# A change to a kernel

A Trainium2 kernel in raw Bass. Each change is traced through the code before it is run; then its result is given, and at the end why.

## The inputs

From the reference program:

~~~python
kernel_name = 'mk_vit_tower_postln_d1_tok_img768_r4_0dd60a'
~~~

The reference program's inputs, by name, type and shape:

~~~text
x: float32 [64, 224, 224, 3]
L0_tok_W: float32 [768, 192]
L0_tok_b: float32 [192]
L0_tok_class_token: float32 [192]
L0_tok_pos_emb: float32 [197, 192]
L0_attn_w_attn: float32 [192, 576]
L0_attn_b_attn: float32 [576]
L0_attn_w_proj: float32 [192, 192]
L0_attn_b_proj: float32 [192]
L0_ffn_Wg: float32 [192, 8]
L0_ffn_W1: float32 [8, 192, 1024]
L0_ffn_W2: float32 [8, 512, 192]
~~~

## The kernel

This version passes the check below. Parts that the changes do not touch are left out, as marked.

~~~python
from contextlib import ExitStack
import concourse.bass as bass
from concourse import mybir
F32 = mybir.dt.float32
F32R = mybir.dt.float32r
F16 = mybir.dt.float16
BF16 = mybir.dt.bfloat16
I32 = mybir.dt.int32
U32 = mybir.dt.uint32
ALU = mybir.AluOpType
ACT = mybir.ActivationFunctionType
AX = mybir.AxisListType
P = 128
B, T, C = 64, 197, 192
N = B * T
NH, HD = 12, 16
KT = 768 // P
C2 = C - P
CH = C // 2
NPAIR = B // 2
TI = T + 1
TP = 2 * TI
T1 = TI - P
STEPS = NH
NSTEP = NPAIR * STEPS
E, K2 = 8, 2
CX = E + C
# ... lines 28 to 42 left out
TILES = [(im, hf, im * TI + hf * P, T1 if hf else P) for im in range(2) for hf in range(2)]
REAL = [T - P if hf else P for _, hf, _, _ in TILES]
VW1 = CH + NH // 2
# ... lines 46 to 48 left out
PIECES = [
    (0, 3, "MX1", 1), (1, 1, "QK0", 0), (2, 1, "QK1", 1), (3, 4, "PR1", 0), (4, 1, "QK2", 1),
    (6, 2, "MX0", 0), (7, 2, "V0", 1), (8, 2, "V1", 0), (9, 3, "PR0", 1), (9, 4, "RT", 0),
    (10, 2, "V2", 1), (11, 2, "V3", 0),
# ... lines 53 to 58 left out
def uses(bank, stages, before=None):
    names = [n for _, _, n, _ in PIECES]
    upto = names.index(before) if before else len(names)
    return sum(1 for _, st, _, b in PIECES[:upto] if b == bank and st in stages)
def uses_before(i, bank):
    if isinstance(i, int):
        return sum(uses(bank, stages_of(n)) for n in range(i))
    return i * uses(bank, ALL) + (uses_before(FIRST, bank) - FIRST * uses(bank, ALL))
# ... lines 67 to 72 left out
        for par in range(2):
# ... lines 74 to 76 left out
def wait(eng, sem, value):
    if not (isinstance(value, int) and value <= 0):
        eng.wait_ge(sem, value)
class Words:
    def __init__(self, eng, words):
        self.eng, self.words, self.n = eng, words, 0
    def wait(self, *waits):
        for sem, value in waits:
            wait(self.eng, sem, value)
        self.n += 1
        w = self.words
        self.eng.tensor_tensor(w[:, self.n:self.n + 1], w[:, 0:1], w[:, 0:1], ALU.add)
def is_step(n):
    return not isinstance(n, int) or 0 <= n < NSTEP
class Banks:
    def __init__(self, i, stages, full, drained):
        self.i, self.stages, self.full, self.drained = i, stages, full, drained
        self.bank = {name: b for _, _, name, b in PIECES}
    def pieces(self, step):
        return [name for s, st, name, _ in PIECES if s == step and st in self.stages]
    def count(self, name):
        b = self.bank[name]
        return uses_before(self.i, b) + uses(b, self.stages, name)
    def wait_free(self, eng, name):
        wait(eng, self.drained[self.bank[name]], self.count(name))
    def wait_full(self, eng, name):
        wait(eng, self.full[self.bank[name]], self.count(name) + 1)
    def is_drained(self, name):
        return self.drained[self.bank[name]], self.count(name) + 1
    def wait_drained(self, eng, name):
        wait(eng, *self.is_drained(name))
class Chain:
    def __init__(self, eng, sem, base):
        self.eng, self.sem, self.base, self.n = eng, sem, base, 0
    def mark(self, ins):
        self.n += 1
        return ins.then_inc(self.sem, 1)
    def sync(self):
        wait(self.eng, *self.last())
# ... lines 116 to 120 left out
def attention_block(nc, d):
    with ExitStack() as ctx:
        def sb(name, shape, dt):
            return ctx.enter_context(nc.sbuf_tensor(name, shape, dt))
        def sem(name):
# ... lines 126 to 138 stand in the diff
        masks = sb("masks", [P, 4, P], BF16)
        identb, maskb, onesb, lowb = (masks[:, n, :] for n in range(4))
        iota8, kbase = sb("iota8", [P, E], F32), sb("kbase", [P, 4, K2], F32)
        valid, tid = sb("valid", [P, 4], F32), sb("tid", [P, 4], F32)
        half = sb("half", [P, 4], F32)
# ... lines 144 to 153 left out
        q = [sb(f"q{n}", [P, 2, 2, NH // 2, TI], F32R) for n in range(2)]
        k = [sb(f"k{n}", [P, 2, NH // 2, TI], F32R) for n in range(2)]
        vp = [sb(f"vp{n}", [P, KV], F32) for n in range(2)]
        wtok = vp[0][:, 0:KT * 2 * P].rearrange("p (a b) -> p a b", a=KT)
        raw = vp[1][:, 0:2 * WA]
        hres = [sb(f"hres{n}", [P, 4, CX], F32) for n in range(2)]
        rm = [sb(f"rm{n}", [P, 2, P], F32) for n in range(2)]
        nm = [sb(f"nm{n}", [P, TI], F32R) for n in range(2)]
# ... lines 162 to 168 stand in the diff
        pay = [sb(f"pay{n}", [P, 4, C + 4], F32) for n in range(2)]
        top = sb("top", [P, 4, E], F32)
        topi = sb("topi", [P, 4, E], U32)
        idf, rank, over, sl = (sb(n, [P, 4, K2], F32) for n in ("idf", "rank", "over", "sl"))
        slot = [sb(f"slot{n}", [P, 4, K2], I32) for n in range(2)]
# ... lines 174 to 177 left out
        shift = sb("shift", [P, 4], F32)
        dif, ex, den = (sb(n, [P, 4], F32) for n in ("dif", "ex", "den"))
        G = [ctx.enter_context(nc.psum_tensor(f"G{n}", [P, 512], F32)) for n in range(2)]
        Y = ctx.enter_context(nc.psum_tensor("Y", [P, 512], F32))
        EB = ctx.enter_context(nc.psum_tensor("EB", [P, 512], F32))
        S = [ctx.enter_context(nc.psum_tensor(f"S{n}", [P, 512], F32)) for n in range(2)]
        ST = [ctx.enter_context(nc.psum_tensor(f"ST{n}", [P, 512], F32)) for n in range(2)]
        s_w, s_const = sem("weights_loaded"), sem("constants_ready")
        s_whi, s_wsplit, s_set = sem("weights_hi"), sem("weights_split"), sem("buffers_set")
        s_blank, s_clear, s_yclear = sem("blank_ready"), sem("lists_cleared"), sem("results_cleared")
        s_bias, s_qset, s_vset = sem("bias_product"), sem("q_and_k_set"), sem("v_set")
        full = [sem("general0_full"), sem("general1_full")]
        drained = [sem("general0_drained"), sem("general1_drained")]
# ... lines 191 to 198 left out
        s_vc, s_pv = sem("v_copied"), sem("pv_done")
        s_yc, s_rd, s_ym = sem("y_copied"), sem("reciprocal_ready"), sem("y_ready")
        s_rb = [sem("reciprocal_spread0"), sem("reciprocal_spread1")]
        s_d3 = sem("vector_step3")
        s_var, s_rstd = sem("variance_ready"), sem("rstd_ready")
        s_dif, s_ex = sem("gate_difference"), sem("gate_exp")
        s_shift = sem("mean_shift")
        s_x1, s_slot = sem("x1_ready"), sem("slots_ready")
        s_st1 = [sem("x1_stored0"), sem("x1_stored1")]
        s_sc = [sem("rows_scattered0"), sem("rows_scattered1")]
        s_avg, s_wg, s_wpg = sem("gate_average"), sem("gate_centred"), sem("gate_folded")
        loads = [(wpt, "wpt"), (wg, "wg"), (bpc, "bpc"), (bqk, "bqk"), (bv, "bv"), (bp, "bp"), (postab, "pos"),
# ... lines 211 to 215 left out
        def body_at(i):
            return Banks(i, stages_of(i) if isinstance(i, int) else ALL, full, drained)
# ... lines 218 to 224 left out
            return par if back % 2 == 0 else 1 - par
        block = ctx.enter_context(nc.Block())
        @block.sync
        def _(sp):
# ... lines 229 to 235 stand in the diff
            sp.dma_start(x[:], d["xt"][1]).then_inc(s_x, 16)
            def store_qk(g, par, t):
                g.wait_drained(sp, f"QK{t}")
                for n, src in enumerate((qk_hi, qk_lo)):
                    dst = d["qk"][par, n, :, t * P:(t + 1) * P, :].rearrange("m p c -> p m c")
                    sp.dma_start(dst, src[t][:].bitcast(F32).rearrange("p (m c) -> p m c", m=2))\
                        .then_inc(s_qkw[par], 16)
            def spread_q(par, im):
                for b in range(2):
                    for c, hl in enumerate((0, 0, 1)):
                        row = 2 * HD * c + HD * b
                        src = d["qk"][par, hl, im, b * C // 2:(b + 1) * C // 2, :]
                        sp.dma_start(q[par][row:row + HD, im, b].bitcast(F32),
                                     src.rearrange("(p j) c -> p j c", p=HD)).then_inc(s_qkr[im][par], 16)
            def spread_k(par, im):
                for c, hl in enumerate((0, 1, 0)):
                    row = 2 * HD * c
                    src = d["qk"][par, hl, im, C:2 * C, :]
                    sp.dma_start(k[par][row:row + 2 * HD, im].bitcast(F32),
                                 src.rearrange("(p j) c -> p j c", p=2 * HD)).then_inc(s_qkr[im][par], 16)
            def body(i, turn, par, stages):
                g = body_at(i)
                for s in range(STEPS):
                    n = (i - 1) * STEPS + s
# ... lines 260 to 266 stand in the diff
                        sp.wait_ge(s_x1, p + 1)
                        for t, (im, hf, _, _) in enumerate(TILES):
                            sp.dma_start(d["x1"][bass.ds(p * (2 * T) + (im * T + hf * P), REAL[t]), :],
# ... lines 270 to 276 stand in the diff
                    if s == 9 and 1 in stages:
                        wait(sp, s_st, (i - 1) * STEPS)
                        spread_q(par, 1)
                    if s == 10 and 1 in stages:
                        spread_k(par, 1)
            run_bodies(sp, body)
            for par in range(2):
                sp.wait_ge(s_st1[par], NPAIR // 2 * 4 * 16)
        @block.gpsimd
        def _(pool):
# ... lines 287 to 300 left out
                x_rest(0, t)
            def body(i, turn, par, stages):
                for s in range(STEPS):
                    m = (i - 1) * STEPS + (s - LAG)
# ... lines 305 to 310 stand in the diff
                        pool.affine_select(out=p32[b][:, :, 0:P], in_=p32[b][:, :, 0:P],
                                           compare_op=ALU.is_ge, fill=0.0, base=0,
                                           pattern=[[0, 2], [1, P]], channel_multiplier=-1)\
                            .then_inc(s_mask, 1)
                        pool.affine_select(out=p32[b][0:T1, :, TI:TI + T1],
                                           in_=p32[b][0:T1, :, TI:TI + T1],
# ... lines 317 to 325 stand in the diff
                        pool.indirect_dma_start(
                            d["lists"][:, :],
                            bass.IndirectOffsetOnAxis(ap=slot[o][0:REAL[t], t, c:c + 1], axis=0),
                            pay[o][0:REAL[t], t, first:first + ROW], None,
                            bounds_check=NSLOT - 1, oob_is_err=False).then_inc(s_sc[o], 16)
                    if s < KT and "E" in stages:
                        x_rest(i + 1, s)
            run_bodies(pool, body)
            for par in range(2):
                pool.wait_ge(s_sc[par], NPAIR // 2 * 8 * 16)
        @block.scalar
        def _(act):
            act.wait_ge(s_blank, 2)
            act.wait_ge(s_w, 16 * (len(loads) + 3))
            act.activation(wtok_hi[:], wtok, ACT.Copy).then_inc(s_whi, 1)
            act.wait_ge(s_wg, 2)
            act.activation(wa_hi[:].rearrange("p a b -> p (a b)"), raw, ACT.Copy).then_inc(s_whi, 1)
            def x_round(p, t):
                act.activation(x_hi[:, t], x[:, t], ACT.Copy).then_inc(s_xhi, 1)
# ... lines 345 to 347 left out
            def clear(i, s):
                if isinstance(i, int) and i < 4 and s % 3 == 1:
# ... lines 350 to 352 left out
                    src = blank[:, n % K2].rearrange("p t c -> p (t c)")
                    act.dma_start(dst, repeat(src, SEG // P // TRIES)).then_inc(s_clear, 16)
                if isinstance(i, int) and i in (4, 5) and s % 3 == 1:
# ... lines 356 to 359 left out
            def body(i, turn, par, stages):
                g = body_at(i)
                for s in range(STEPS):
                    m = (i - 1) * STEPS + (s - LAG)
                    if s % 3 == 2 and is_step((i - 1) * STEPS + (s - 1) - LAG_PV):
                        im, j, back = value_step(s - 1)
                        grp = j // 3
                        u = (i - back) * 4 + (im * 2 + grp)
                        wait(act, s_ym, u - 1)
                        act.wait_ge(s_pv, (i - 1) * STEPS + (s - LAG_PV))
                        act.activation(ysb[0:VW1, grp, :], Y[0:VW1, 0:TI], ACT.Copy).then_inc(s_yc, 1)
                    if is_step(m):
                        b = s % 3
                        act.wait_ge(s_st, m + 1)
                        wait(act, s_pv, m - 2)
                        act.activation(p32[b][:, :, 0:TI], ST[0][:, 0:TP].rearrange("p (h c) -> p h c", h=2),
                                       ACT.Exp, scale=SCALE)
                        act.activation(p32[b][0:T1, :, TI:TI + T1],
                                       ST[1][0:T1, 0:2 * T1].rearrange("p (h c) -> p h c", h=2),
                                       ACT.Exp, scale=SCALE).then_inc(s_exp, 1)
                    if s % 3 == 0 and is_step((i - 1) * STEPS + (s - 2) - LAG_PV):
                        im, j, back = value_step(s - 2)
                        grp = j // 3
                        u = (i - back) * 4 + (im * 2 + grp)
                        act.wait_ge(s_rd, u + 1)
                        src = rd[CH:VW1, grp, :].unsqueeze(1).broadcast_to([NH // 2, HD, TI])
                        act.dma_start(rb[:, grp, :], src).then_inc(s_rb[grp], 16)
                    if s == 0 and 1 in stages:
                        if not isinstance(i, int) or i >= 2:
                            body_at(i - 1).wait_drained(act, "V3")
                        for t in range(2):
                            act.wait_ge(s_ed, i * 2 + (t + 1))
                            act.activation((h0_hi, h1)[t][par][:], ht[t][:], ACT.Copy).then_inc(s_hhi, 1)
                    for name in g.pieces(s):
                        src = G[g.bank[name]]
                        if name[:2] == "QK":
                            t = int(name[2:])
                            if t == 0:
                                wait(act, s_qkw[1 - par], (turn + par) * (QW * 16))
                            g.wait_full(act, name)
                            act.activation(qk_hi[t][:], src[:, 0:TP], ACT.Identity,
                                           bias=bqk[:, t:t + 1]).then_inc(s_qkhi, 1)
                        elif name[:2] == "MX":
                            im = int(name[2])
                            g.wait_full(act, name)
                            wait(act, s_nmd[im], (i - 2 if im else i - 1) * 16)
                            act.activation(nm[im][0:NH, :], src[0:NH, 0:TI], ACT.Copy)\
                                .then_inc(drained[g.bank[name]], 1)
# ... lines 408 to 411 left out
                        elif name[0] == "V":
                            t = int(name[1])
                            im, hf, _, rows = TILES[t]
                            g.wait_full(act, name)
                            if t < 2:
                                wait(act, s_pv, (i - 2) * STEPS + 6)
                            else:
                                wait(act, s_pv, (i - 2) * STEPS + 12)
                            dst = bass.AP(vp[im], hf * NH * VW1,
# ... lines 421 to 432 stand in the diff
                        if s == 7:
                            ins.then_inc(s_x1, 1)
                    if s < KT and "E" in stages:
                        if s == 0:
# ... lines 437 to 439 left out
                    if s == 8 and "E" in stages and (not isinstance(i, int) or i + 2 < NPAIR):
# ... lines 441 to 447 left out
        def _(pe):
            pe.wait_ge(s_w, 16 * (len(loads) + 3))
            pe.wait_ge(s_set, SETS)
            for f in range(2):
                mm = pe.matmul(G[0][:, 0:E], share[:], wg[:, f, :], start=(f == 0), stop=(f == 1))
            mm.then_inc(s_avg, 1)
            pe.wait_ge(s_wg, 2)
            for h in range(2):
                for f in range(2):
                    mm = pe.matmul(G[1][0:CH, h * E:(h + 1) * E], wpt[:, f, h * CH:(h + 1) * CH], wgc[:, f, :],
                                   start=(f == 0), stop=(f == 1))
# ... lines 459 to 465 stand in the diff
            pe.wait_ge(s_wsplit, 1)
            def five(out, lhs, rhs):
                for n in range(5):
                    mm = pe.matmul(out, lhs[n], rhs[n], start=(n == 0), stop=(n == 4))
                return mm
            def embed(p, ft, k0):
                if ft == 0:
                    pe.wait_ge(s_xlo, p * KT + (k0 + 2))
                if k0 == 0:
                    wait(pe, s_ed, p * 2 + ft)
                w = slice(ft * P, (ft + 1) * P)
# ... lines 477 to 485 left out
            def turned_scores(im, j, qt, kt):
                rows = slice(0, ROWS_QK + 1)
                pe.matmul(ST[0][:, 0:TP], kt[rows, im, j, 0:P], qt[rows, im, :, j, :],
                          start=True, stop=True)
                return pe.matmul(ST[1][0:T1, 0:2 * T1], kt[rows, im, j, P:TI], qt[rows, im, :, j, P:TI],
                                 start=True, stop=True)
            def scores(im, j, qt, kt):
                rows = slice(0, ROWS_QK)
                for b in range(2):
                    pe.matmul(S[1][0:T1, b * TI:(b + 1) * TI], qt[rows, im, b, j, P:TI],
# ... lines 496 to 499 left out
                own = S[1][0:T1, 0:TP].rearrange("p (h c) -> p h c", h=2)[:, :, P:TI]
                return pe.matmul(own, identb[0:T1, 0:T1], repeat(maskb[0:T1, 0:T1], 2), start=False, stop=True)
            def values(im, j, b):
                for hh in range(2):
# ... lines 504 to 506 left out
                    pe.matmul(Y[0:VW1, 0:TI], v0, p32[b][:, hh, 0:TI],
                              start=(h % 6 == 0), stop=False)
                    mm = pe.matmul(Y[0:VW1, P:TI], v1, p32[b][0:T1, hh, TI:TI + T1],
                                   start=False, stop=(h % 6 == 5))
                return mm
            def body(i, turn, par, stages):
                g = body_at(i)
                for s in range(STEPS):
                    n = (i - 1) * STEPS + s
                    if is_step(n - LAG):
                        im, j, back = score_step(s)
                        pr = parity(par, back)
                        if j == 0:
                            pe.wait_ge(s_nmd[im], (i - back + 1) * 16)
                        wait(pe, s_exp, n - LAG)
# ... lines 522 to 528 stand in the diff
                    if is_step(n - LAG_PV):
                        im, j, back = value_step(s)
                        m = n - LAG_PV
                        if j % 3 == 0:
                            wait(pe, s_yc, (i - back) * 4 + (im * 2 + j // 3))
                        if j == 0:
                            pe.wait_ge(s_vset, 2)
                            pe.wait_ge(s_vc, (i - back) * 4 + (2 * im + 2))
                        pe.wait_ge(s_mask, m * 2 + 2)
                        values(im, j, (s + 1) % 3).then_inc(s_pv, 1)
                    for name in g.pieces(s):
                        b = g.bank[name]
                        if name[:2] == "MX":
# ... lines 542 to 544 left out
                            pe.transpose(G[b][:, 0:P], rm[im][:, 0, :], ident[:])
                            pe.transpose(G[b][:, P:TI], rm[im][0:T1, 1, :], ident[0:T1, 0:T1])\
                                .then_inc(full[b], 1)
                        elif name[:2] == "QK":
# ... lines 549 to 552 left out
                            w = slice(t * P, (t + 1) * P)
                            five(G[b][:, 0:TP],
# ... lines 555 to 558 left out
                        elif name[0] == "V":
                            t, hp = int(name[1]), 1 - par
                            g.wait_free(pe, name)
                            _, _, col, rows = TILES[t]
                            c = slice(col, col + rows)
                            w, v = slice(2 * C, WA), slice(2 * C, 3 * C + E)
                            out, outv = G[b][0:rows, 0:C + CX], G[b][0:rows, 0:CX]
# ... lines 566 to 570 left out
                                .then_inc(full[b], 1)
                        elif name[:2] == "PR":
                            im = int(name[2])
                            pe.wait_ge(s_ym, (i - (3 if im else 2)) * 4 + (2 * im + 2))
                            g.wait_free(pe, name)
# ... lines 576 to 583 stand in the diff
                            pe.wait_ge(s_dif, i - 2)
                            g.wait_free(pe, name)
                            w = 4 * K2 * E
                            pe.matmul(G[b][:, 0:w], onesb, acc[:, 0:4].rearrange("p a b -> p (a b)"),
                                      start=True, stop=False)
                            pe.matmul(G[b][:, 0:w], lowb, ohb[:].rearrange("p a b -> p (a b)"),
                                      start=False, stop=True)
                            pe.matmul(G[b][:, w:w + K2 * E], onesb, acc[:, 4], start=True, stop=True)\
                                .then_inc(full[b], 1)
                    if "E" in stages and s in EMBED:
                        embed(i + 1, *EMBED[s])
            run_bodies(pe, body)
        @block.vector
        def _(dve):
            for n in range(2):
                dve.memset(q[n][:].bitcast(F32), 0.0).then_inc(s_qset, 1)
# ... lines 600 to 605 stand in the diff
            dve.tensor_copy(bps[:], bpc[:].unsqueeze(2).broadcast_to([CH, 2, P])).then_inc(s_const, 1)
            dve.wait_ge(s_avg, 1)
            gates = raw.rearrange("p (a b) -> p a b", a=2)[:, :, 3 * C:3 * C + E]
# ... lines 609 to 615 stand in the diff
            dve.tensor_tensor(wa_lo[:].rearrange("p a b -> p (a b)"), raw,
# ... lines 617 to 623 stand in the diff
            dve.wait_ge(s_vset, 2)
            for n in range(2):
                dve.memset(bass.AP(vp[n], CH, [[KV, P], [6 * VW1, 4], [VW1 + 1, 6]]), 1.0).then_inc(s_vset, 1)
# ... lines 627 to 633 stand in the diff
                dve.scalar_tensor_tensor(
                    out=ht[t][:].rearrange("p (a b) -> p a b", a=2),
                    in0=EB[:, 0:TP].rearrange("p (a b) -> p a b", a=2),
                    scalar=1.0 / 255.0, in1=repeat(addend[:, t], 2),
                    op0=ALU.mult, op1=ALU.add).then_inc(s_ed, 1)
            embedded(0, 0)
            embedded(0, 1)
            def body(i, turn, par, stages):
                g = body_at(i)
                p = i - 3
                ch = Chain(dve, s_d3, p * D3)
                pb = pay[1 - par]
                for s in range(STEPS):
                    n = (i - 1) * STEPS + s
                    if 2 in stages:
                        im, j = s // 6, s % 6
                        if j == 0:
                            if im:
                                wait(dve, s_nmd[1], (i - 2) * 16)
                            else:
                                wait(dve, s_nmd[0], (i - 1) * 16)
# ... lines 655 to 657 left out
                                          AX.X, ALU.max, negate=True)
                        dve.tensor_reduce(rm[im][0:T1, 1, j:j + 7:6],
                                          S[1][0:T1, 0:TP].rearrange("p (h c) -> p h c", h=2),
                                          AX.X, ALU.max, negate=True).then_inc(s_m, 1)
                    if s % 3 == 2 and is_step(n - LAG_PV - 4):
# ... lines 663 to 669 stand in the diff
                        grp = j // 3
                        u = (i - back) * 4 + (im * 2 + grp)
                        wait(dve, s_ym, u - 1)
                        dve.wait_ge(s_yc, u + 1)
                        dve.reciprocal(rd[CH:VW1, grp, :], ysb[CH:VW1, grp, :])\
                            .then_inc(s_rd, 1)
                    if s == 0 and 1 in stages:
# ... lines 677 to 682 left out
                    for name in g.pieces(s):
                        b = g.bank[name]
                        src = G[b]
                        if name[:2] == "QK":
                            t = int(name[2])
                            dve.wait_ge(s_qkhi, i * 3 + (t + 1))
                            dve.scalar_tensor_tensor(
# ... lines 690 to 704 stand in the diff
                                rows = TILES[t][3]
                                ins = dve.tensor_tensor(r[0:rows, t, :],
                                                        src[0:rows, hf * CX:(hf + 1) * CX],
                                                        hr[0:rows, t, :], ALU.add)
                            ins.then_inc(drained[b], 1)
                            if name == "PR1":
                                body_at(i - 1).wait_drained(dve, "PR0")
                                g.wait_drained(dve, "PR1")
                                for t in range(4):
                                    ins = dve.bn_stats(stats[:, t, :], r[:, t, E:])
                                ch.mark(ins)
                                words.wait(ch.last())
                                for t in range(4):
# ... lines 718 to 723 stand in the diff
                            g.wait_full(dve, name)
                            w = 4 * K2 * E
                            ch.mark(dve.tensor_tensor(
                                pos[:], src[:, 0:w].rearrange("p (a b) -> p a b", a=4),
                                repeat(carry[:], 4), ALU.add))
                            ch.sync()
                            dve.tensor_tensor(carry[:], src[:, w:w + K2 * E], carry[:], ALU.add)\
                                .then_inc(drained[b], 1)
                            ch.mark(dve.tensor_tensor(po[:], pos[:], ohb[:], ALU.mult))
                            ch.sync()
                            ch.mark(dve.tensor_reduce(
                                rank[:], po[:].rearrange("p a (b c) -> p a b c", b=K2), AX.X, ALU.add))
                            ch.mark(dve.scalar_tensor_tensor(
                                out=sl[:], in0=idf[:], scalar=float(K2 * SEG), in1=kbase[:],
                                op0=ALU.mult, op1=ALU.add))
                    if s == 6 and 4 in stages:
                        words.wait(ch.last())
                        for t in range(4):
                            ins = dve.max(top[:, t, :], r[:, t, 0:E])
                        ch.mark(ins)
                        words.wait(ch.last())
                        for t in range(4):
                            ins = dve.max_index(topi[:, t, :], top[:, t, :], r[:, t, 0:E])
                        ch.mark(ins)
                    if s == 7 and 4 in stages:
                        ch.sync()
                        ch.mark(dve.tensor_copy(idf[:], topi[:, :, 0:K2]))
                        ch.sync()
                        ch.mark(dve.tensor_tensor(
                            oh[:], iota8[:].unsqueeze(1).unsqueeze(1).broadcast_to([P, 4, K2, E]),
                            idf[:].unsqueeze(3).broadcast_to([P, 4, K2, E]), ALU.is_equal))
                        ch.sync()
                        ch.mark(dve.tensor_tensor(
                            ohb[:], oh[:].rearrange("p a b c -> p a (b c)"),
                            valid[:].unsqueeze(2).broadcast_to([P, 4, K2 * E]), ALU.mult))
                        ch.sync()
                        for t in range(4):
                            ch.mark(dve.tensor_tensor(acc[:, t + 1], acc[:, t], ohb[:, t], ALU.add))
                            ch.sync()
                        ch.mark(dve.tensor_tensor(dif[:], top[:, :, 1], top[:, :, 0], ALU.subtract))
                        ch.sync()
# ... lines 765 to 770 stand in the diff
                        ch.mark(dve.tensor_tensor(sl[:], sl[:], rank[:], ALU.add))
                        ch.sync()
                        ch.mark(dve.tensor_tensor(slot[o][:], sl[:], over[:], ALU.add))
                        dve.wait_ge(s_ex, p + 1)
                        ch.mark(dve.tensor_scalar(den[:], ex[:], 1.0, None, ALU.add))
                        ch.sync()
                        ch.mark(dve.reciprocal(pb[:, :, C + 2], den[:]))
                        ch.mark(dve.tensor_copy(pb[:, :, C + 3], tid[:]))
                        ch.mark(dve.tensor_scalar(pb[:, :, 1], tid[:], float(N), None, ALU.add))
                        ch.sync()
                        ch.mark(dve.tensor_scalar(tid[:], tid[:], float(2 * T), None, ALU.add))
                        dve.tensor_tensor(pb[:, :, 0], ex[:], pb[:, :, C + 2], ALU.mult)\
                            .then_inc(s_slot, 1)
# ... lines 784 to 797 stand in the diff
def expert_block(nc, d):
    CPE = K2 * SEG // TILE3
    NC2 = 2 * CPE
    W1C = 2 * 2 * HID
    with ExitStack() as ctx:
        def sb(name, shape, dt):
            return ctx.enter_context(nc.sbuf_tensor(name, shape, dt))
        def sem(name):
            return ctx.enter_context(nc.semaphore(name))
# ... lines 807 to 812 left out
        rows = [sb(f"rows{n}", [P, 3, ROW], F32) for n in range(2)]
# ... lines 814 to 841 left out
        def weight_piece(j):
            if j < 8:
                w = W1C // 8
                return slice(j * w, (j + 1) * w), (j // 4, slice(j % 4 * w, (j % 4 + 1) * w))
            m = (j - 8) * (HM // 2)
            return slice(W1C + m * C, W1C + (m + HM // 2) * C), slice(m, m + HM // 2)
        def parts(j, e):
            cols, to = weight_piece(j)
            src = raw[e][:, cols]
            if j < 8:
                return src, w1_hi[e][:, to[0], to[1]], w1_lo[e][:, to[0], to[1]]
            return src.rearrange("p (m c) -> p m c", c=C), w2[e][:, to, 0, :], w2[e][:, to, 1, :]
        block = ctx.enter_context(nc.Block())
        @block.sync
        def _(sp):
            sp.dma_start(ident[:], d["ident"]).then_inc(s_id, 16)
            for e in range(2):
                sp.dma_start(raw[e][:], d["wexp"][e]).then_inc(s_raw[e], 16)
            chunk_rows = d["lists"].rearrange("(n p t) c -> n p t c", p=P, t=3)
            with loop(sp, 0, E // 2) as it:
                for cc in range(NC2):
                    if cc < 2:
                        sp.wait_ge(s_split, it * NC2 + cc if cc else it * NC2)
                    else:
                        sp.wait_ge(s_split, it * NC2 + (cc - 1))
                    sp.dma_start(rows[cc % 2][:], chunk_rows[it * NC2 + cc])\
                        .then_inc(s_rows[cc % 2], 16)
                    if cc % CPE == 2:
                        e = cc // CPE
                        sp.wait_ge(s_wlo, it * 20 + 10 * (e + 1))
                        sp.dma_start(raw[e][:], d["wexp"][it * 2 + (e + 2)]).then_inc(s_raw[e], 16)
        @block.gpsimd
        def _(pool):
# ... lines 875 to 878 left out
            for j in range(10):
                src, hi, _ = parts(j, 0)
                pool.tensor_copy(hi, src).then_inc(s_whi, 1)
            def scatter(it, cc, t):
                n = 3 * cc + t
                words.wait((s_yout, it * (3 * NC2) + (n + 1)))
# ... lines 885 to 889 left out
            def columns_twice(it, cc):
                q, (x0, _, _) = cc % 2, layout(cc)
                words.wait((s_rows[q], it * (NC2 // 2 * 16) + 16 * (cc // 2 + 1)),
# ... lines 893 to 896 left out
            with loop(pool, 0, E // 2) as it:
                columns_twice(it, 0)
                for cc in range(NC2):
# ... lines 900 to 904 left out
                    words.wait((s_ug, it * (4 * NC2) + 4 * cc))
                    src, hi, _ = parts(j, e)
                    pool.tensor_copy(hi, src).then_inc(s_whi, 1)
# ... lines 908 to 915 left out
        def _(pe):
# ... lines 917 to 926 left out
            def first(it, cc, m):
# ... lines 928 to 936 left out
                for bank, c in ((GT[m % 2], HID + m * P), (UP[m % 2], m * P)):
                    w = slice(c, c + P)
                    for k, (a, b) in enumerate(((w1_hi[e][:, 0, w], x0_hi[q]), (w1_hi[e][:, 0, w], x0_lo[q]),
                                                (w1_lo[e][:, 0, w], x0_hi[q]), (w1_hi[e][:, 1, w], x1[q]),
                                                (w1_lo[e][:, 1, w], x1[q]))):
                        mm = pe.matmul(bank[:, 0:TILE3], a, b[:], start=(k == 0), stop=(k == 4))
                mm.then_inc(s_ug, 1)
            def second(it, cc, t):
# ... lines 945 to 951 left out
                c = slice(t * P, (t + 1) * P)
# ... lines 953 to 976 left out
        def _(act):
            def rows_hi(it, cc):
                act.wait_ge(s_xt, it * NC2 + (cc + 1))
                act.activation(x0_hi[cc % 2][:], XT[0][:, 0:TILE3], ACT.Copy).then_inc(s_xhi, 1)
                act.activation(x1[cc % 2][:], XT[1][:, 0:TILE3], ACT.Copy).then_inc(s_xhi, 1)
            def y_lo(it, cc, t):
                n = 3 * cc + t
                act.wait_ge(s_y, it * (3 * NC2) + (n + 1))
                act.activation(ylo[n % 2][:], Y[n % 2][:, C:2 * C], ACT.Copy,
                               scale=wt[cc % 4][:, t:t + 1]).then_inc(s_ylo, 1)
            def hidden_hi(it, cc, m):
                act.wait_ge(s_a, it * (4 * NC2) + (4 * cc + m + 1))
                act.activation(a_hi[cc % 2][:, m], a32[m % 2][:], ACT.Copy).then_inc(s_ahi, 1)
# ... lines 990 to 1005 left out
        def _(dve):
            def split_piece(k, j, e):
                dve.wait_ge(s_whi, k)
                src, hi, lo = parts(j, e)
                dve.tensor_tensor(lo, src, hi.bitcast(F32), ALU.subtract).then_inc(s_wlo, 1)
# ... lines 1011 to 1027 left out
            def y_out(it, cc, t):
# ... lines 1029 to 1032 left out
                dve.scalar_tensor_tensor(out=yout[q][:], in0=Y[n % 2][:, 0:C], scalar=wt[cc % 4][:, t:t + 1],
                                         in1=ylo[n % 2][:], op0=ALU.mult, op1=ALU.add).then_inc(s_yout, 1)
# ... lines 1035 to 1038 left out
            with loop(dve, 0, E // 2) as it:
                rows_lo(it, 0)
                for cc in range(NC2):
                    for m in range(HM):
                        dve.wait_ge(s_alo, it * (4 * NC2) + max(4 * cc + m - 1, 0))
                        dve.wait_ge(s_gate, it * (4 * NC2) + (4 * cc + m + 1))
                        dve.tensor_tensor(a32[m % 2][:], UP[m % 2][:, 0:TILE3], gate[m % 2][:], ALU.mult)\
# ... lines 1046 to 1056 left out
def last_block(nc, d, out):
    TPP = 6
    NB = 4
# ... lines 1060 to 1064 left out
    with ExitStack() as ctx:
        def sb(name, shape, dt):
            return ctx.enter_context(nc.sbuf_tensor(name, shape, dt))
        def sem(name):
            return ctx.enter_context(nc.semaphore(name))
# ... lines 1070 to 1072 left out
        mv = [sb(f"t_mv{n}", [P, TPP, 2], F32) for n in range(NB)]
        var, rstd, shift = ([sb(f"t_{name}_{n}", [P, TPP], F32) for n in range(NB)]
                            for name in ("var", "rstd", "shift"))
# ... lines 1076 to 1079 left out
        s_stat, s_mv, s_var, s_rstd = sem("t_stats"), sem("t_mean"), sem("t_variance"), sem("t_rstd")
        s_shift, s_o = sem("t_shift"), sem("t_out_ready")
# ... lines 1082 to 1097 left out
        def _(sp):
            def body(c, turn, q, rows, t):
                wait(sp, s_o, c - (NB - 1))
                for dst, v, ap, f in ((a, x_v, d["x1"], 0), (y0, y0_v, d["y"], 0), (y1, y1_v, d["y"], N)):
                    src = v[c] if rows == P else rest(ap, f)
                    sp.dma_start(dst[q][0:rows, 0:t, :], src).then_inc(s_in[q], 16)
            chunks(sp, body)
        @block.gpsimd
        def _(pool):
# ... lines 1107 to 1109 left out
            def power(c, q, rows, t):
                pool.wait_ge(s_var, c + 1)
                wait(pool, s_o, c - (NB - 1))
                pool.tensor_tensor(rstd[q][0:rows, 0:t], var[q][0:rows, 0:t], half[0:rows, 0:t],
                                   ALU.pow).then_inc(s_rstd, 1)
            def body(c, turn, q, rows, t):
                pool.wait_ge(s_in[q], (turn + 1) * 48)
                pool.tensor_tensor(a[q][0:rows, 0:t], a[q][0:rows, 0:t], y0[q][0:rows, 0:t],
                                   ALU.add).then_inc(s_sum, 1)
                if not isinstance(c, int) or c:
# ... lines 1120 to 1123 left out
        def _(dve):
            words = Words(dve, word_v)
            dve.wait_ge(s_half, 2)
            def turned_mean(c, q, rows, t):
                dve.wait_ge(s_rstd, c + 1)
                dve.scalar_tensor_tensor(out=shift[q][0:rows, 0:t], in0=mv[q][0:rows, 0:t, 0], scalar=-1.0,
                                         in1=rstd[q][0:rows, 0:t], op0=ALU.mult, op1=ALU.mult)\
                    .then_inc(s_shift, 1)
            def body(c, turn, q, rows, t):
                dve.wait_ge(s_sum, c + 1)
                dve.tensor_tensor(a[q][0:rows, 0:t], a[q][0:rows, 0:t], y1[q][0:rows, 0:t],
                                  ALU.add).then_inc(s_all, 1)
# ... lines 1136 to 1139 left out
                if not isinstance(c, int) or c:
                    turned_mean(c - 1, (q - 1) % NB, P, TPP)
                words.wait((s_stat, c + 1), (s_o, c - (NB - 1)))
                for n in range(t):
                    ins = dve.bn_aggr(mv[q][0:rows, n, :], stats[q][0:rows, n, :])
                ins.then_inc(s_mv, 1)
                dve.wait_ge(s_mv, c + 1)
                dve.tensor_scalar(var[q][0:rows, 0:t], mv[q][0:rows, 0:t, 1], EPS, None, ALU.add)\
# ... lines 1148 to 1151 left out
        def _(act):
            def body(c, turn, q, rows, t):
                wait(act, s_st[q], turn * 16)
                act.wait_ge(s_shift, c + 1)
                for n in range(t):
                    ins = act.activation(o[q][0:rows, n, :], a[q][0:rows, n, :], ACT.Identity,
                                         bias=shift[q][0:rows, n:n + 1], scale=rstd[q][0:rows, n:n + 1])
# ... lines 1159 to 1165 left out
def build(nc, d, out):
    d = dict(d)
    d["qk"] = nc.dram_tensor("qk_features", [2, 2, 2, 2 * C, TI], F32).ap()
# ... lines 1169 to 1174 left out
def kernel(x, L0_tok_W, L0_tok_b, L0_tok_class_token, L0_tok_pos_emb, L0_attn_w_attn,
# ... lines 1176 to 1184 left out
    xt = np.zeros((NPAIR, P, KT, 2, TI), f32)
# ... lines 1186 to 1191 left out
    def halves(w):
        return w.reshape(2, CH, -1).transpose(1, 0, 2)
# ... lines 1194 to 1198 left out
    ins["wp"] = halves(np.asarray(L0_attn_w_proj))
    ins["wpt"] = halves(np.asarray(L0_attn_w_proj).T)
    ins["bqk"] = ba[:2 * C].reshape(3, P).T
    ins["bv"] = ba[2 * C:].reshape(2, CH).T
    bp = np.asarray(L0_attn_b_proj)
    ins["bpc"] = bp.reshape(2, CH).T
    ins["bp"] = np.broadcast_to(np.concatenate([np.zeros(E, f32), bp]), (P, CX))
    def image_columns(t):
        full = np.zeros((C, TI), f32)
# ... lines 1208 to 1226 left out
    ins["tid"] = np.stack([im * T + hf * P + n for im, hf, _, _ in TILES], axis=1).astype(f32)
# ... lines 1228 to 1237 left out
~~~

## The check

Each version is built for the chip and then run in the instruction-level simulator with its race detector on. The run must end, and the outputs must be finite and agree with the reference within bounds. A version can fail by a data race, a semaphore race, a deadlock, NaN or inf, wrong values, a read of memory that it has not written, or a refusal by the build. The simulator fills memory that was never written with NaN and refuses most reads of bytes that still belong to an earlier tile.

## Change 1, to the kernel above

~~~diff
--- before.py
+++ after.py
@@ -126,13 +126,13 @@
             return ctx.enter_context(nc.semaphore(name))
         wtok_hi, wtok_lo = (sb(n, [P, KT, 2 * P], F32R) for n in ("wtok_hi", "wtok_lo"))
         wa_hi, wa_lo = sb("wa_hi", [P, 2, WA], F32R), sb("wa_lo", [P, 2, WA], F32R)
-        wp, wpt = sb("wp", [CH, 2, CX], F32), sb("wp_turned", [CH, 2, C], F32)
+        wp, wpt = sb("wp", [CH + 1, 2, CX], F32), sb("wp_turned", [CH, 2, C], F32)
         wg, wgc = sb("wg", [CH, 2, E], F32), sb("wg_centred", [CH, 2, E], F32)
         share, bpc = sb("share", [CH, P], F32), sb("bp_columns", [CH, 2], F32)
         bps = sb("bp_wide", [CH, 2, P], F32)
         bqk, bv = sb("bqk", [P, 3], F32), sb("bv", [CH, 2], F32)
         bvs = sb("bv_columns", [CH, 2, P], F32)
-        bp, bres = sb("bp", [P, CX], F32), sb("bres", [P, CX], F32)
+        bp = sb("bp", [P, CX], F32)
         postab, biastab = sb("postab", [P, 2, TI], F32), sb("biastab", [P, 2, TI], F32)
         addend = sb("addend", [P, 2, TI], F32)
         ident = sb("ident", [P, P], F32)
@@ -162,7 +162,7 @@
         p32 = [sb(f"p32_{n}", [P, 2, TI + T1], F32) for n in range(3)]
         ysb = sb("ysb", [P, 2, TI], F32)
         rd, rb = sb("rd", [P, 2, TI], F32), sb("rb", [CH, 2, TI], F32)
-        y = [sb(f"y{n}", [CH, 2, TI], F32) for n in range(2)]
+        y = [sb(f"y{n}", [CH + 1, 2, TI], F32) for n in range(2)]
         r = sb("r", [P, 4, CX], F32)
         stats, mv = sb("stats", [P, 4, 6], F32), sb("mv", [P, 4, 2], F32)
         rstd = sb("rstd", [P, 4], F32)
@@ -229,7 +229,7 @@
             sp.dma_start(wtok, d["wtok"]).then_inc(s_w, 16)
             sp.dma_start(raw, d["raw"]).then_inc(s_w, 16)
             sp.dma_start(x[:], d["xt"][0]).then_inc(s_x, 16)
-            sp.dma_start(wp[:, :, E:], d["wp"]).then_inc(s_w, 16)
+            sp.dma_start(wp[0:CH, :, E:], d["wp"]).then_inc(s_w, 16)
             for dst, name in loads:
                 sp.dma_start(dst[:], d[name]).then_inc(s_w, 16)
             sp.wait_ge(s_xlo, KT)
@@ -260,7 +260,7 @@
                     if 1 in stages and s in (2, 3, 5):
                         if s == 2:
                             wait(sp, s_s, (i - 1) * STEPS)
-                            sp.wait_ge(s_qset, 3)
+                            sp.wait_ge(s_qset, 5)
                         store_qk(g, par, (2, 3, 5).index(s))
                     if s == 8 and 4 in stages:
                         p, po_ = i - 3, 1 - par
@@ -270,7 +270,7 @@
                                          pay[po_][0:REAL[t], t, 2:2 + C]).then_inc(s_st1[po_], 16)
                     if s == 7 and 1 in stages:
                         wait(sp, s_st, (i - 2) * STEPS + 6)
-                        sp.wait_ge(s_qset, 3)
+                        sp.wait_ge(s_qset, 5)
                         sp.wait_ge(s_qkw[par], (turn + 1) * (QW * 16))
                         spread_q(par, 0)
                         spread_k(par, 0)
@@ -305,6 +305,9 @@
                     if s == 4 and 4 in stages:
                         pool.wait_ge(s_var, i - 2)
                         pool.tensor_tensor(rstd[:], rstd[:], half[:], ALU.pow).then_inc(s_rstd, 1)
+                        pool.wait_ge(s_rstd, i - 2)
+                        wait(pool, s_x1, i - 3)
+                        pool.tensor_tensor(shift[:], mv[:, :, 0], rstd[:], ALU.mult).then_inc(s_shift, 1)
                     if is_step(m):
                         b = s % 3
                         words.wait((s_exp, m + 1))
@@ -317,9 +320,9 @@
                                            compare_op=ALU.is_ge, fill=0.0, base=0,
                                            pattern=[[0, 2], [1, T1]], channel_multiplier=-1)\
                             .then_inc(s_mask, 1)
-                    if s < 8 and 5 in stages:
-                        p, o = i - 4, par
-                        t, c = s // 2, s % 2
+                    if s % 3 != 2 and 5 in stages:
+                        p, o, n = i - 4, par, s // 3 * 2 + s % 3
+                        t, c = n // 2, n % 2
                         if s == 0:
                             words.wait((s_clear, 16 * LISTS), (s_slot, p + 1))
                         first = 2 if c == 0 else 0
@@ -421,12 +424,21 @@
                                           [[KV, rows], [6 * VW1, 2], [VW1 + HD, 6], [1, HD]])
                             act.activation(dst, src[0:rows, 0:C].rearrange("p (g h e) -> p g h e", g=2, h=6),
                                            ACT.Copy).then_inc(s_vc, 1)
+                            if 4 in stages:
+                                g.wait_drained(act, "PR1")
+                            act.activation(hres[1 - par][0:rows, t, :], src[0:rows, C:C + CX], ACT.Copy)\
+                                .then_inc(drained[g.bank[name]], 1)
                         elif name == "RT":
                             act.wait_ge(s_dif, i - 2)
                             act.activation(ex[:], dif[:], ACT.Exp).then_inc(s_ex, 1)
                     if s in (6, 7) and 4 in stages:
                         o = 1 - par
-                        act.wait_ge(s_shift, i - 2)
+                        if s == 6:
+                            act.wait_ge(s_shift, i - 2)
+                            if not isinstance(i, int) or i >= 5:
+                                done = turn - 2 + par
+                                act.wait_ge(s_st1[o], done * 4 * 16)
+                                act.wait_ge(s_sc[o], done * 8 * 16)
                         for t in (0, 1) if s == 6 else (2, 3):
                             ins = act.activation(pay[o][:, t, 2:2 + C], r[:, t, E:], ACT.Identity,
                                                  bias=shift[:, t:t + 1], scale=rstd[:, t:t + 1])
@@ -459,7 +471,7 @@
             mm.then_inc(s_wpg, 1)
             pe.wait_ge(s_const, 4)
             for f in range(2):
-                pe.matmul(G[1][:, 0:CX], bvs[:, f, :], wp[:, f, :], start=(f == 0), stop=False)
+                pe.matmul(G[1][:, 0:CX], bvs[:, f, :], wp[0:CH, f, :], start=(f == 0), stop=False)
             for f in range(2):
                 mm = pe.matmul(G[1][:, 0:E], bps[:, f, :], wgc[:, f, :], start=False, stop=(f == 1))
             mm.then_inc(s_bias, 1)
@@ -522,7 +534,7 @@
                         turned_scores(im, j, q[pr], k[pr]).then_inc(s_st, 1)
                     if 2 in stages:
                         if s % 6 == 0:
-                            pe.wait_ge(s_qset, 3)
+                            pe.wait_ge(s_qset, 5)
                             pe.wait_ge(s_qkr[s // 6][1 - par], (turn + par) * (QR * 16))
                         wait(pe, s_m, n)
                         scores(s // 6, s % 6, q[1 - par], k[1 - par]).then_inc(s_s, 1)
@@ -576,8 +588,9 @@
                             for hf in range(2):
                                 rows, col = T1 if hf else P, hf * P
                                 for f in range(2):
+                                    feat = slice(0, CH + 1 - f)
                                     mm = pe.matmul(G[b][0:rows, hf * CX:(hf + 1) * CX],
-                                                   y[im][:, f, col:col + rows], wp[:, f, :],
+                                                   y[im][feat, f, col:col + rows], wp[feat, f, :],
                                                    start=(f == 0), stop=(f == 1))
                             mm.then_inc(full[b], 1)
                         elif name == "RT":
@@ -600,6 +613,8 @@
             for n in range(2):
                 ins = dve.memset(k[n][ROWS_QK:ROWS_QK + 1].bitcast(F32), 1.0)
             ins.then_inc(s_qset, 1)
+            for n in range(2):
+                dve.memset(y[n][CH:CH + 1, 0, :], 1.0).then_inc(s_qset, 1)
             dve.wait_ge(s_w, 16 * (len(loads) + 3))
             dve.tensor_tensor(addend[:], postab[:], biastab[:], ALU.add).then_inc(s_const, 1)
             dve.tensor_copy(bvs[:], bv[:].unsqueeze(2).broadcast_to([CH, 2, P])).then_inc(s_const, 1)
@@ -609,7 +624,7 @@
             dve.tensor_tensor(gates, gates, repeat(G[0][:, 0:E], 2), ALU.subtract).then_inc(s_wg, 1)
             dve.tensor_tensor(wgc[:], wg[:], repeat(G[0][0:CH, 0:E], 2), ALU.subtract).then_inc(s_wg, 1)
             dve.wait_ge(s_wpg, 1)
-            dve.tensor_copy(wp[:, :, 0:E], G[1][0:CH, 0:2 * E].rearrange("p (a b) -> p a b", a=2))\
+            dve.tensor_copy(wp[0:CH, :, 0:E], G[1][0:CH, 0:2 * E].rearrange("p (a b) -> p a b", a=2))\
                 .then_inc(s_const, 1)
             dve.wait_ge(s_whi, 2)
             dve.tensor_tensor(wtok_lo[:], wtok, wtok_hi[:].bitcast(F32), ALU.subtract)
@@ -617,7 +632,7 @@
                               wa_hi[:].rearrange("p a b -> p (a b)").bitcast(F32), ALU.subtract)\
                 .then_inc(s_wsplit, 1)
             dve.wait_ge(s_bias, 1)
-            dve.tensor_tensor(bres[:], G[1][:, 0:CX], bp[:], ALU.add).then_inc(s_const, 1)
+            dve.tensor_tensor(wp[CH:CH + 1, 0, :], G[1][CH:CH + 1, 0:CX], bp[CH:CH + 1], ALU.add).then_inc(s_const, 1)
             dve.wait_ge(s_wsplit, 1)
             for n in range(2):
                 dve.memset(vp[n][:], 0.0).then_inc(s_vset, 1)
@@ -627,7 +642,7 @@
             dve.wait_ge(s_set, SETS)
             dve.wait_ge(s_const, 5)
             words = Words(dve, word_v)
-            D3 = 24
+            D3 = 25
             def embedded(p, t):
                 dve.wait_ge(s_ef, p * 2 + (t + 1))
                 wait(dve, s_hlo, p * 2)
@@ -663,7 +678,7 @@
                         im, j, back = value_step(s - 4)
                         grp = j // 3
                         dve.wait_ge(s_rb[grp], ((i - back) * 2 + (im + 1)) * 16)
-                        dve.tensor_tensor(y[im][:, grp, :], ysb[0:CH, grp, :], rb[:, grp, :],
+                        dve.tensor_tensor(y[im][0:CH, grp, :], ysb[0:CH, grp, :], rb[:, grp, :],
                                           ALU.mult).then_inc(s_ym, 1)
                     if s % 3 == 2 and is_step(n - LAG_PV - 1):
                         im, j, back = value_step(s - 1)
@@ -690,15 +705,11 @@
                                 out=qk_lo[t][:], in0=src[:, 0:TP], scalar=bqk[:, t:t + 1],
                                 in1=qk_hi[t][:].bitcast(F32), op0=ALU.add, op1=ALU.subtract)\
                                 .then_inc(drained[b], 1)
-                        elif name[0] == "V":
-                            t = int(name[1])
-                            dve.wait_ge(s_vc, (i - 1) * 4 + (t + 1))
-                            rows = TILES[t][3]
-                            dve.tensor_tensor(hres[1 - par][0:rows, t, :], src[0:rows, C:C + CX],
-                                              bres[0:rows, :], ALU.add).then_inc(drained[b], 1)
                         elif name[:2] == "PR":
                             im = int(name[2])
                             hr = hres[1 - par if im else par]
+                            body_at(i - (2 if im else 1)).wait_drained(dve, "V3" if im else "V1")
+                            body_at(i - (2 if im else 1)).wait_drained(dve, "V2" if im else "V0")
                             g.wait_full(dve, name)
                             for hf in range(2):
                                 t = 2 * im + hf
@@ -718,6 +729,7 @@
                                     ins = dve.bn_aggr(mv[:, t, :], stats[:, t, :])
                                 ch.mark(ins)
                                 ch.sync()
+                                ch.mark(dve.tensor_scalar(mv[:, :, 0], mv[:, :, 0], -1.0, None, ALU.mult))
                                 dve.tensor_scalar(rstd[:], mv[:, :, 1], EPS, None, ALU.add)\
                                     .then_inc(s_var, 1)
                         elif name == "RT":
@@ -765,6 +777,10 @@
                         dve.tensor_tensor(dif[:], dif[:], rstd[:], ALU.mult).then_inc(s_dif, 1)
                     if s == 10 and 4 in stages:
                         o = 1 - par
+                        if not isinstance(i, int) or p >= 2:
+                            done = turn - 2 + par
+                            dve.wait_ge(s_st1[o], done * 4 * 16)
+                            dve.wait_ge(s_sc[o], done * 8 * 16)
                         ch.sync()
                         ch.mark(dve.tensor_scalar(over[:], rank[:], float(CAP), FAR,
                                                   ALU.is_ge, ALU.mult))
@@ -784,14 +800,6 @@
                         assert ch.n == D3, ch.n
                     if s == 8 and "E" in stages:
                         embedded(i + 1, 0)
-                    if s == 5 and 4 in stages:
-                        if not isinstance(i, int) or p >= 2:
-                            done = turn - 2 + par
-                            dve.wait_ge(s_st1[1 - par], done * 4 * 16)
-                            dve.wait_ge(s_sc[1 - par], done * 8 * 16)
-                        dve.wait_ge(s_rstd, p + 1)
-                        dve.scalar_tensor_tensor(out=shift[:], in0=mv[:, :, 0], scalar=-1.0, in1=rstd[:],
-                                                 op0=ALU.mult, op1=ALU.mult).then_inc(s_shift, 1)
                 if "E" in stages:
                     embedded(i + 1, 1)
             run_bodies(dve, body)
~~~

### Trace

1. Hunks in order.
- Allocation: `wp` grows to 97 partitions (CH = 96), `bres` goes.
- `y` grows to 97 partitions.
- The load goes to `wp[0:CH, :, E:]`.
- The `s_qset` waits go from 3 to 5 (sync twice, PE once).
- Pool, s == 4: waits on `s_rstd` and `s_x1`, then writes `shift`.
- Pool scatter: steps 0,1,3,4,6,7,9,10.
- ACT: copies `hres` after V, and takes the pay-buffer waits at s == 6.
- PE: the bias product reads `wp[0:CH]`; PR uses 97 rows for f = 0 and 96 for f = 1.
- DVE setup: memsets `y` row 96, writes `wp` row 96.
- DVE body: D3 = 25, V branch removed, PR waits added, `mv` negated, pay waits moved to s == 10, the s == 5 shift block removed.

2. New rows. Row 96 of `wp[:, 0, :]` is written by `dve.tensor_tensor(wp[CH:CH + 1, 0, :], G[1][CH:CH + 1, 0:CX], bp[CH:CH + 1], ALU.add)`, all 200 columns, one PSUM input, every operand starting at partition 96. `G[1]` holds the same row on every partition because `bvs` and `bps` are broadcast along their columns. Row 96 of f = 1 is never written, and `feat = slice(0, CH + 1 - f)` stops at 96 there. DVE does `dve.wait_ge(s_const, 5)` before any `s_ym` increment, and PE's PR waits on `s_ym`, which orders the bias row before its readers.

3. `s_qset`: two for `q`, one for `k`, two for `y`, total 5. The three printed waits say 5. `y` products go to `[0:CH]`, so the ones survive.

4. Does the bias still count once? The old sum was PR + (V part + `bres`); now row 96 of ones times the bias row is added in PR, and `hres` is the plain copy. The sum is the same.

5. `hres` read after write. PR0 in body i handles pair i-2, written by V0/V1 of body i-1; PR1 handles pair i-3, written by V2/V3 of body i-2. The new `wait_drained` calls name those bodies and both banks (V0, V2 in bank 1; V1, V3 in bank 0). Body 3 PR1 looks at body 1, where stage 2 first runs. `clear` handles integer bodies 4 and 5, so a symbolic i - 2 still lands in bodies with all stages, where the linear count holds.

6. `hres` write after read. ACT in body i writes `hres[1 - par]` for pair i-1; the previous owner is pair i-3, read by PR0 in body i-1 and PR1 in body i. `g.wait_drained(act, "PR1")` covers the last, and DVE is FIFO. Bodies 1 and 2 have no previous owner. ACT needs only DVE's s = 3 at its s = 7, so no cycle appears.

7. The removed V branch also carried `dve.wait_ge(s_vc, ...)`. Does `r` lose protection? ACT reads `r` at s = 6 and 7; DVE overwrites tiles 0,1 at PR0, s = 9. PE's PR0 must wait for bank 1, whose prior user V0 is drained by ACT at s = 7, after its s = 6 pieces. In body 33 there is no V, but DVE's `dve.wait_ge(s_yc, u + 1)` at s = 8 meets ACT's Y copy at s = 8. That holds.

8. Scatter and pay. n = s//3*2 + s%3 gives 0..7. ACT waits for `s_st1[o]` and `s_sc[o]` before overwriting `pay[o]`, and DVE repeats it at s = 10 before `slot[o]`. Body i = 5 is p = 2, so the guards agree.

9. Chain count: one `ch.mark` added for the `mv` negation, 24 to 25; the removed shift op was not marked. The `s_var` increment follows the negation on FIFO DVE, so Pool reads negated means.

10. The removed s == 5 block took three waits with it. Two moved. The third was `dve.wait_ge(s_rstd, p + 1)`. Who on DVE still reads `rstd`? At s = 7: `dve.tensor_tensor(dif[:], dif[:], rstd[:], ALU.mult).then_inc(s_dif, 1)`. Its bytes are rewritten in place by `pool.tensor_tensor(rstd[:], rstd[:], half[:], ALU.pow).then_inc(s_rstd, 1)`. The lines before the multiply are `ch.sync()` calls and `words.wait(ch.last())`, all on `s_d3`, which only DVE increments. Pool now waits on `s_rstd`, and DVE does not.

11. Can another path order them? In middle bodies possibly: Pool's masks follow the pow on Pool, PE's `pe.wait_ge(s_mask, m * 2 + 2)` sees them, and a later `s_s` from PE could reach DVE before s = 7. The LAG constants are left out, so this is not relied upon.

12. The last bodies decide. Stage 4 handles pair i-3, so pair 31 runs in body 34; stage 2 ends at body 32. In body 34 there are no scores, no QK, V or MX0 pieces and no embedding. DVE's PR1 at s = 3 waits on PE's PR1 and on old V drains, then issues `s_var`. Pool's pow can start only after `s_var`. DVE goes on through `max`, `max_index` and the s = 7 chain. Any remaining value work comes from earlier score steps: PR1's `s_ym` wait of (34 - 3)*4 + 4 = 128 means all 32*4 results were already produced, so no `s_yc` or `s_rb` wait remains after it. ACT's `s_shift` wait at s = 6 signals `s_x1` only, which DVE does not wait on there.

13. So in body 34 the pow's write and the multiply's read of `rstd` have no order. The architecture page of the Trainium skill says engines run in parallel and meet only through semaphores. DVE may well be slower in practice, since it has many small operations to do first, but that is timing alone. If the read came early, the gate would be scaled by the raw variance.

14. Ranking: the bias row, the `hres` move and the pay waits close on printed lines. The `rstd` read does not; in the tail body it is unordered whatever the unseen lags are. The forecast is a data race on `rstd` between Pool's pow and DVE's `dif` multiply, reported by the race detector; wrong values are a less likely first sign.

Verdict before the run: it fails with a data race (chance of passing: 9 in 100).

### Result

The version failed with a data race.

~~~text
RaceCondition: Single-core race (core 0)
READ(rstd) without proper synchronization with prior op WRITE(rstd) which is Pool instruction #1675, but this READ is only synchronized with Pool instructions through #1670.
Prior Instruction I-1479 :  PL TensorTensor wait:S[variance_ready]>=31 out=[dt.float32@rstd_set:[[4, 128], [1, 4]]] in=[dt.float32@rstd_set:[[4, 128], [1, 4]], dt.float32@half_set:[[4, 128], [1, 4]]] op=AluOpType.pow  update:S[rstd_ready]++1
Current Instruction I-8167 : DVE TensorTensor wait:S[vector_step3]>=763 out=[dt.float32@dif_set:[[4, 128], [1, 4]]] in=[dt.float32@dif_set:[[4, 128], [1, 4]], dt.float32@rstd_set:[[4, 128], [1, 4]]] op=AluOpType.mult  update:S[gate_difference]++1
~~~

## Trying a fix

Step 10 names it. `variance_ready`>=31 belongs to Pool's pow, in body 33 for pair 30; `vector_step3`>=763 = 30*25+13 belongs to DVE's `dif` multiply, one body before step 12's. The multiply needs the dropped `s_rstd` wait at `p + 1`.

~~~diff
--- before.py
+++ after.py
@@ -775,4 +775,5 @@
                         ch.mark(dve.tensor_tensor(dif[:], top[:, :, 1], top[:, :, 0], ALU.subtract))
                         ch.sync()
+                        dve.wait_ge(s_rstd, p + 1)
                         dve.tensor_tensor(dif[:], dif[:], rstd[:], ALU.mult).then_inc(s_dif, 1)
                     if s == 10 and 4 in stages:
~~~

Pool raises `s_rstd` once per pair, so `p + 1` covers this pair's pow. The next pow waits on a later `s_var` from DVE, so its increment is ordered after the new wait. Pool's pow needs nothing that DVE does after s == 3 of the same body for that pair, and DVE waited for it at s == 5 before, so a deadlock is unlikely. `D3` stays 25. A second fault in bodies 33 to 35, hidden until now, is the remaining risk. Chance of passing: 88 in 100.

The patched version passed the check.

The run confirms that one wait before the multiply closes the reported race and that no second fault was hidden in bodies 33 to 35, as far as the checker looks; the patched version was not run on a chip. The patch cures the fault and keeps every part of the change. It gives up only the freedom of DVE to pass Pool's pow at that line. The old place, `s == 5`, would also serve.

## Why change 1 failed

The rule is in the code and in the architecture page of the Trainium skill: engines meet only through semaphores, so a read on DVE of bytes that Pool rewrites needs a wait that follows Pool's completion, either directly on Pool's semaphore or through another engine that waited for it. Before the change, `dve.wait_ge(s_rstd, p + 1)` at `s == 5` protected the later multiply too. A chip is exposed as well: an early read would scale the gate by variance plus `EPS`, not by the raw variance that step 13 names.

The trace in hindsight. Step 10 decided it, and step 13 named the right pair of instructions.

Step 12 worked the case in body 34; the message reports it one body earlier, where stage 2 has already ended. Step 11 left the middle bodies open because the LAG constants are not printed. A report at p = 30, with none for an earlier pair, fits its guessed path but does not prove it.

Step 7's order in body 33 rests on `LAG_PV`, also not printed. The pass of the patched version settles that doubt for the checker, along with the `hres`, pay and bias doubts of steps 2 to 8. The count of 25 in step 9 agrees with the message.

To carry over. When an operation moves to another engine and its block is deleted, check every later reader on the old engine for data that only the deleted waits ordered. Include the last bodies of the pipeline, where other stages no longer supply an order by accident.
